# A change to a kernel

A Trainium2 kernel in raw Bass for eight cores. Each change is traced through the code before it is run; then its result is given, and at the end why.

## The inputs

From the reference program:

~~~python
kernel_name = 'mk_seq_preln_d1_jaxref_1024_a85ac7'
def setup_inputs(seed: int = 0):
    np.random.seed(seed)
    _w = jnp.asarray
    def _L0_attn_setup():
        import jax, jax.numpy as jnp
        import numpy as np
        N_HEAD = 16
        key = jax.random.key(seed)
        ks = jax.random.split(key, 5)
        B, T, C = (4, 1024, 1024)
        d = C // N_HEAD
        x = jax.random.normal(ks[0], (B, T, C), dtype=jnp.float32)
        w_attn = jax.random.normal(ks[1], (C, 3 * C), dtype=jnp.float32) * 0.02
        w_proj = jax.random.normal(ks[2], (C, C), dtype=jnp.float32) * 0.02
        embk = 0.02 * jax.random.normal(ks[3], (T, d), dtype=jnp.float32)
        embv = 0.02 * jax.random.normal(ks[4], (T, d), dtype=jnp.float32)
        return {'x': x, 'w_attn': w_attn, 'w_proj': w_proj, 'embk': embk, 'embv': embv}
    _L0_attn_in = _L0_attn_setup()
    def _L0_ffn_setup():
        import jax, jax.numpy as jnp
        import numpy as np
        B, S, D, H, E = (4, 2048, 1024, 2048, 8)
        key = jax.random.key(seed)
        ks = jax.random.split(key, 8)
        scale = 0.02
        return {'x': jax.random.normal(ks[0], (B, S, D), dtype=jnp.float32), 'Wr': jax.random.normal(ks[1], (D, E), dtype=jnp.float32) * scale, 'br': jnp.zeros((E,), dtype=jnp.float32), 'W1': jax.random.normal(ks[2], (E, D, H), dtype=jnp.float32) * scale, 'b1': jnp.zeros((E, H), dtype=jnp.float32), 'W2': jax.random.normal(ks[3], (E, H, D), dtype=jnp.float32) * scale, 'b2': jnp.zeros((E, D), dtype=jnp.float32)}
    _L0_ffn_in = _L0_ffn_setup()
    _d = {
        "L0_attn_x": _L0_attn_in["x"],
        "L0_attn_w_attn": _L0_attn_in["w_attn"],
        "L0_attn_w_proj": _L0_attn_in["w_proj"],
        "L0_attn_embk": _L0_attn_in["embk"],
        "L0_attn_embv": _L0_attn_in["embv"],
        "L0_ffn_Wr": _L0_ffn_in["Wr"],
        "L0_ffn_br": _L0_ffn_in["br"],
        "L0_ffn_W1": _L0_ffn_in["W1"],
        "L0_ffn_b1": _L0_ffn_in["b1"],
        "L0_ffn_W2": _L0_ffn_in["W2"],
        "L0_ffn_b2": _L0_ffn_in["b2"],
    }
    _x0 = _d["L0_attn_x"]
    _d["L0_attn_x"] = jax.random.normal(jax.random.fold_in(jax.random.key(seed), 1), (8, 2048, 1024), dtype=_x0.dtype)
    del _x0
    return _d
~~~

## The kernel

This version passes the check below. Parts that the changes do not touch are left out, as marked.

~~~python
import numpy as np
import ml_dtypes
import concourse.bass as bass
import concourse.mybir as mybir
from concourse.bass_utils import run_bass_kernel_spmd
from concourse.bass import AP
from contextlib import ExitStack
F32 = mybir.dt.float32
U32 = mybir.dt.uint32
I32 = mybir.dt.int32
BF16 = mybir.dt.bfloat16
AF = mybir.ActivationFunctionType
ALU = mybir.AluOpType
AXX = mybir.AxisListType.X
T = 2048
C = 1024
NT = 16
HD = 2048
NE = 8
NEGBIG = -1.0e30
NV = 256
# ... lines 22 to 24 left out
WR = 1280
PAD = 384
# ... lines 27 to 38 stand in the diff
        self.uses = [0] * size
        self.n = 0
# ... lines 41 to 111 left out
def build():
    nc = bass.Bass("TRN2", target_bir_lowering=False)
    x_in = nc.dram_tensor("x", [T, C], F32, kind="ExternalInput").ap()
    w_attn = nc.dram_tensor("w_attn", [C, 3 * C], F32, kind="ExternalInput").ap()
# ... lines 116 to 126 stand in the diff
    pcol_in = nc.dram_tensor("pcol", [128, 2], F32, kind="ExternalInput").ap()
# ... lines 128 to 138 stand in the diff
    stage1 = projection_order()
    stage2 = attention_order()
# ... lines 141 to 143 left out
    grp_no = {}
    for kind, a, b in stage1 + stage2:
        if kind in ("k", "qk"):
            banks.take((kind, a, b))
        elif kind in ("q", "v", "r"):
# ... lines 149 to 154 left out
        elif kind in ("yt", "xt"):
# ... lines 156 to 163 left out
    with ExitStack() as gctx:
        E = gctx.enter_context
        def sem(name):
            return E(nc.semaphore(name))
        eye_sb = E(nc.sbuf_tensor("eye_sb", [128, 128], BF16))
        upper_sb = E(nc.sbuf_tensor("upper_sb", [128, 128], BF16))
        onesm_sb = E(nc.sbuf_tensor("onesm_sb", [128, 128], BF16))
        crow_sb = E(nc.sbuf_tensor("crow_sb", [128, NCROW], F32))
# ... lines 172 to 174 left out
        wr_sb = E(nc.sbuf_tensor("wr_sb", [128, 64], BF16))
        ekr_sb = E(nc.sbuf_tensor("ekr_sb", [128, ND], BF16))
        evf_sb = E(nc.sbuf_tensor("evf_sb", [128, 64], F32))
        st_sb = E(nc.sbuf_tensor("st_sb", [128, 64], F32))
        cst_sb = E(nc.sbuf_tensor("cst_sb", [128, 8], F32))
# ... lines 180 to 184 left out
        s_const = sem("s_const")
        s_ms = sem("s_ms")
# ... lines 187 to 189 left out
        s_xsz = sem("s_xsz")
# ... lines 191 to 202 left out
        s_exp = sem("s_exp")
        s_pw = [sem(f"s_pw{k}") for k in range(4)]
        s_bt = [sem(f"s_bt{k}") for k in range(3)]
        s_av = sem("s_av")
        s_yr = sem("s_yr")
# ... lines 208 to 215 left out
        s_bld = sem("s_bld")
        s_rt = sem("s_rt")
# ... lines 218 to 234 stand in the diff
        with ExitStack() as actx:
            A = actx.enter_context
            q_sb = A(nc.sbuf_tensor("q_sb", [128, NT * XW], BF16))
            pt_sb = A(nc.sbuf_tensor("pt_sb", [128, 3 * 1024], BF16))
            neg_sb = A(nc.sbuf_tensor("neg_sb", [128, 128], BF16))
            evr_sb = A(nc.sbuf_tensor("evr_sb", [128, 8 * 64], BF16))
            A(nc.sbuf_tensor("gap_sb", [128, 128], BF16))
            k_sb = A(nc.sbuf_tensor("k_sb", [128, 8 * T], BF16))
            v_sb = A(nc.sbuf_tensor("v_sb", [128, 16 * C], BF16))
            with ExitStack() as p1:
                B = p1.enter_context
                xnT = B(nc.sbuf_tensor("xnT", [128, 2 * 8 * 512], BF16))
                wqkv_sb = B(nc.sbuf_tensor("wqkv_sb", [128, 8 * 3072], BF16))
# ... lines 248 to 255 stand in the diff
            bt_sb = A(nc.sbuf_tensor("bt_sb", [128, 6 * ND], BF16))
            s_sb = A(nc.sbuf_tensor("s_sb", [128, 2 * T], F32))
            wproj_sb = A(nc.sbuf_tensor("wproj_sb", [128, 8 * C], BF16))
            y_sb = A(nc.sbuf_tensor("y_sb", [128, C], BF16))
            yT_sb = A(nc.sbuf_tensor("yT_sb", [128, C], BF16))
            ps_s = [A(nc.psum_tensor(f"ps_s{k}", [128, 512], F32)) for k in range(4)]
            ps_t = [A(nc.psum_tensor(f"ps_t{k}", [128, 1024], BF16)) for k in range(2)]
# ... lines 263 to 277 stand in the diff
            r16_sb = A(nc.sbuf_tensor("r16_sb", [128, 5 * 16], F32))
            r8_sb = A(nc.sbuf_tensor("r8_sb", [128, 4 * 8], F32))
            cmp_sb = A(nc.sbuf_tensor("cmp_sb", [128, 8 * 23], F32))
            eb_sb = A(nc.sbuf_tensor("eb_sb", [128, 3 * NB], F32))
            pos_sb = A(nc.sbuf_tensor("pos_sb", [128, NT], U32))
            widx_sb = A(nc.sbuf_tensor("widx_sb", [128, NB], U32))
        steps = [(n % 2) * NA + n // 2 for n in range(NB)]
        last_group = max(grp_no, key=grp_no.get)
        N_MS = 9
        N_NEG = NSLOT * 2 * 16
        q_f = q_sb[:].bitcast(F32).tensor
        q_i = q_sb[:].bitcast(I32).tensor
        def xt(i):
            return xt_sb[:, (i % 2) * C:(i % 2 + 1) * C]
# ... lines 292 to 295 left out
        def xn2(i):
            return q_sb[:, i * XW:i * XW + C]
# ... lines 298 to 321 left out
        def key_chunks(v):
            return chunks((v // 16 + 1) * 128)
        def count(u, ring, by=16):
            return by * (u // ring + 1)
        def w1(q, k0, k1):
            return w_sb[:, q * 32768 + k0 * HD:q * 32768 + k1 * HD]
# ... lines 328 to 338 stand in the diff
            return AP(t16.tensor, t16.offset, [t16.ap[0], [1, NT], [0, 8]])
# ... lines 340 to 353 stand in the diff
        def bank_ready(eng, key):
            k, use = bank_of[key]
            eng.wait_ge(s_full[k], use + 1)
            return k
        def tbank_ready(eng, key):
            k, use = tbanks.at[key]
            eng.wait_ge(s_tfull[k], use + 1)
            return k
        def first_stage_over(eng):
# ... lines 363 to 369 stand in the diff
                if t >= 2:
                    sp.wait_ge(s_xn, t - 1)
                sp.dma_start(out=xt(t), in_=x_in[t * 128:(t + 1) * 128, :]).then_inc(s_x[t % 2], 16)
            sp.wait_ge(s_ms, N_MS)
            for n in range(NSLOT * 2):
                sp.dma_start(out=rs[n * 128:(n + 1) * 128, 128 + ND:WR], in_=neg_sb[:]).then_inc(s_neg, 16)
                sp.dma_start(out=rs[n * 128:(n + 1) * 128, 0:128], in_=zero_sb[:, 0:128]).then_inc(s_neg, 16)
            for n in range(NSLOT * 2):
# ... lines 378 to 384 stand in the diff
                if kind in ("rw", "rd", "pw", "bt"):
                    lo, n = first_key(i), (i + 1) * 128
# ... lines 387 to 417 left out
                elif kind == "bt":
# ... lines 419 to 421 left out
                    for hh in range(2):
                        row = ((u % NSLOT) * 2 + hh) * 128
# ... lines 424 to 426 left out
                elif kind == "xl":
# ... lines 428 to 430 left out
                    sp.dma_start(out=xt(i), in_=x_in[i * 128:(i + 1) * 128, :]).then_inc(s_xq[i % 2], 16)
                elif kind == "xst":
# ... lines 433 to 458 stand in the diff
                o = (n % 2) * 32
                act.wait_ge(s_st, 3 * (n + 1))
                act.activation(st_sb[:, o + 16:o + 17], st_sb[:, o + 14:o + 15], AF.Ln, bias=cst_sb[:, 0:1]).then_inc(s_rs, 1)
# ... lines 462 to 485 left out
            for kind, u, b in stage2:
# ... lines 487 to 515 left out
                elif kind == "xt":
                    k = tbank_ready(act, ("xt", u))
                    bank_ready(act, ("proj", u, 1))
                    act.copy(yT_sb[:], ps_t[k][:]).then_inc(s_tfree[k], 1)
# ... lines 520 to 532 stand in the diff
            w = min(8, v // 16 + 1 - 8 * g) * 128
            k = tbank_ready(eng, ("t", key))
            if n >= 3:
                eng.wait_ge(s_av, n - 2)
            copy(pt_sb[:, (n % 3) * 1024:(n % 3) * 1024 + w], ps_t[k][:, 0:w]).then_inc(s_tfree[k], 1)
        def vector_prog(dve):
            dve.memset(cst_sb[:, 0:1], 1e-5).then_inc(s_ms, 1)
            dve.memset(cst_sb[:, 1:2], -0.5).then_inc(s_ms, 1)
            dve.memset(cst_sb[:, 2:3], 0.0).then_inc(s_ms, 1)
            dve.memset(cst_sb[:, 3:4], 0.125).then_inc(s_ms, 1)
            dve.memset(onesm_sb[:], 1.0).then_inc(s_ms, 1)
            dve.memset(zero_sb[:], 0.0).then_inc(s_ms, 1)
            dve.memset(neg_sb[:], NEGBIG).then_inc(s_ms, 1)
            dve.memset(AP(q_sb[:].tensor, C + 4, [[NT * XW, 128], [XW, NT], [1, XW - C - 4]]), 0.0).then_inc(s_ms, 1)
            dve.memset(sum_sb[:], 0.0).then_inc(s_ms, 1)
            dve.memset(fill_sb[:], 0.0).then_inc(s_fill, 1)
            dve.wait_ge(s_fill, 1)
            dve.memset(fill_sb[:, C + 2:C + 4].bitcast(U32), OUT).then_inc(s_fill, 1)
# ... lines 551 to 585 left out
            for kind, u, b in stage2:
                if kind == "qk":
# ... lines 588 to 599 left out
                    if e <= lo:
                        zero = rel(u, -1, 0)
                        bias = AP(zero.tensor, zero.offset, [zero.ap[0], [0, e - a]])
                    else:
                        bias = rel(u, a - lo, e - lo)
# ... lines 605 to 622 left out
                elif kind == "proj":
                    x = xt(u)
                    dve.wait_ge(s_xq[u % 2], 16 * (u // 2 + 1))
                    for dc in range(2):
                        k = bank_ready(dve, ("proj", u, dc))
                        dve.tensor_tensor(x[:, dc * 512:(dc + 1) * 512], ps_s[k][:], x[:, dc * 512:(dc + 1) * 512],
                                          ALU.add).then_inc(s_free[k], 1)
                    bank_done(dve, ("proj", u, 0))
                    bank_done(dve, ("proj", u, 1))
                    norm_stats(NT + u, x)
# ... lines 633 to 640 stand in the diff
                    dve.tensor_tensor(lg_sb[:, u * 8:(u + 1) * 8], ps_s[k][:, 0:8], br_sb[:], ALU.add).then_inc(s_free[k], 1)
            bank_done(dve, ("lg", NT - 1))
# ... lines 643 to 658 left out
            dve.tensor_copy(AP(q_f, 512, [[NT * XW // 2, 128], [XW // 2, NT]]), gate16).then_inc(s_rt, 1)
            dve.tensor_copy(AP(q_i, 513, [[NT * XW // 2, 128], [XW // 2, NT]]), tokid_sb[:]).then_inc(s_rt, 1)
# ... lines 661 to 671 stand in the diff
            c8 = cmp_sb[:, 0:64].rearrange("p (e f) -> p e f", f=8)
            dve.tensor_tensor(c8, AP(nb8.tensor, nb8.offset, [nb8.ap[0], [0, 8], [1, 8]]),
                              low88.rearrange("p (e f) -> p e f", f=8), ALU.mult).then_inc(s_rt, 1)
            dve.wait_ge(s_rt, 15)
            dve.tensor_reduce(end8, c8, axis=AXX, op=ALU.add).then_inc(s_rt, 1)
# ... lines 677 to 683 stand in the diff
            dve.tensor_tensor(lg_sb[:], lg_sb[:], oh_sb[:], ALU.mult).then_inc(s_rt, 1)
            dve.wait_ge(s_rt, 20)
            dve.tensor_reduce(pos16, per_tile(lg_sb[:]), axis=AXX, op=ALU.add).then_inc(s_rt, 1)
# ... lines 687 to 698 left out
            dve.tensor_scalar(wf, same, float(OUT), pcol_sb[:, 0:1], ALU.mult, ALU.add).then_inc(s_rt, 1)
            dve.wait_ge(s_rt, 28)
            dve.scalar_tensor_tensor(widx_sb[:], eb, 128.0, wf, ALU.mult, ALU.add).then_inc(s_rt, 1)
# ... lines 702 to 727 stand in the diff
                if use > 0:
# ... lines 729 to 735 left out
            def transposes(key, src, n):
                k = tbank_free(key)
                for cb in range(n):
                    ins = pe.transpose(ps_t[k][:, cb * 128:(cb + 1) * 128], src[:, cb * 128:(cb + 1) * 128], eye_sb[:])
                ins.then_inc(s_tfull[k], 1)
            pe.wait_ge(s_const, NCONST)
            for kind, g, p in stage1:
# ... lines 743 to 753 left out
                for kk in range(8):
                    xcol = (g % 2) * 4096 + kk * 512
                    if kind == "v":
                        ins = pe.matmul(ps_s[k][:], xnT[:, xcol + (p // 2) * 128:xcol + (p // 2 + 1) * 128],
                                        wqkv_sb[:, kk * 3072 + 2 * C + (p % 2) * 512:kk * 3072 + 2 * C + (p % 2 + 1) * 512],
                                        start=(kk == 0), stop=(kk == 7))
                    else:
                        wcol = kk * 3072 + (C if kind == "k" else 0) + p * 128
                        ins = pe.matmul(ps_s[k][:], wqkv_sb[:, wcol:wcol + 128], xnT[:, xcol:xcol + 512],
# ... lines 763 to 768 left out
            for kind, u, b in stage2:
                if kind == "r":
                    nd = distances(u // 16)
                    a, e = chunks(nd)[b]
                    half = 64 * (u % 2)
# ... lines 774 to 784 left out
                elif kind == "av":
# ... lines 786 to 793 left out
                    for j in range(min(8, i + 1 - 8 * g)):
                        col = (8 * g + j) * C + h * 64
                        ins = pe.matmul(ps_y[h // 8][:, (h % 8) * 64:(h % 8 + 1) * 64], pt_sb[:, o + j * 128:o + (j + 1) * 128],
                                        v_sb[:, col:col + 64], start=(opens and j == 0), stop=False, skip_group_check=True)
                    ins.then_inc(s_av, 1)
                elif kind == "yrel":
# ... lines 800 to 802 left out
                    for j in range(nt):
                        ins = pe.matmul(ps_y[h // 8][:, (h % 8) * 64:(h % 8 + 1) * 64], bt(u)[:, j * 128:(j + 1) * 128],
# ... lines 805 to 810 left out
                elif kind == "proj":
# ... lines 812 to 815 left out
                    for dc in range(2):
                        k = bank_free(("proj", u, dc))
                        for kk in range(8):
                            ins = pe.matmul(ps_s[k][:], yT_sb[:, kk * 128:(kk + 1) * 128],
# ... lines 820 to 825 left out
                elif kind == "lg":
# ... lines 827 to 829 left out
                    for kk in range(8):
                        ins = pe.matmul(ps_s[k][:, 0:8], yT_sb[:, kk * 128:(kk + 1) * 128], wr_sb[:, kk * 8:(kk + 1) * 8],
# ... lines 832 to 835 left out
            for d in range(1, 17):
                ins = pe.matmul(ps_rank[:, d * 8:136], onesm_sb[:], oh_sb[:, 0:(17 - d) * 8],
                                start=False, stop=(d == 16), skip_group_check=True)
            ins.then_inc(s_rank, 1)
            def onehot(n):
                b = steps[n]
                return ohx_sb[:, b * 128:(b + 1) * 128]
# ... lines 843 to 860 stand in the diff
                pe.wait_ge(s_free[k], banks.uses[k])
                pe.wait_ge(s_free[2 + k], rbanks.uses[k])
# ... lines 863 to 890 stand in the diff
            gp.dma_start(out=ekr32[0:64, :], in_=ekr_in).then_inc(s_const, 16)
            gp.dma_start(out=ekr32[64:128, :], in_=ekr_in).then_inc(s_const, 16)
            for j in range(3):
# ... lines 894 to 896 left out
                if j == 0:
                    gp.dma_start(out=evr32.rearrange("p (n d) -> p n d", d=64),
                                 in_=evr_in.rearrange("(n p) d -> p n d", p=128)).then_inc(s_const, 16)
                    gp.dma_start(out=evf_sb[:], in_=AP(evr_in.tensor, 0, [[0, 128], [1, 64]])).then_inc(s_const, 16)
                    gp.dma_start(out=upper_sb[:], in_=upper_in).then_inc(s_const, 16)
                    gp.dma_start(out=crow_sb[:], in_=AP(crow_in.tensor, 0, [[0, 128], [1, NCROW]])).then_inc(s_const, 16)
# ... lines 903 to 912 stand in the diff
            gp.tensor_copy(btab_sb[0:8, :], bt32_sb[0:8, :]).then_inc(s_btab, 1)
            gp.tensor_copy(btab_sb[32:40, :], bt32_sb[32:40, :]).then_inc(s_btab, 1)
            gp.wait_ge(s_btab, 3)
            gp.tensor_tensor(bt32_sb[32:40, :], bt32_sb[32:40, :], btab_sb[32:40, :], ALU.subtract).then_inc(s_btab, 1)
            gp.wait_ge(s_btab, 4)
# ... lines 918 to 941 stand in the diff
                                      q_sb[:, i * XW:(i + 1) * XW].bitcast(I32), None,
# ... lines 943 to 980 stand in the diff
        with nc.Block() as block:
# ... lines 982 to 987 left out
    return nc
# ... lines 989 to 995 stand in the diff
    pcol[32:40, 1] = np.arange(8)
# ... lines 997 to 1002 stand in the diff
        _BUILD_CACHE["nc"] = build()
    return _BUILD_CACHE["nc"]
def kernel(L0_attn_x, L0_attn_w_attn, L0_attn_w_proj, L0_attn_embk, L0_attn_embv,
           L0_ffn_Wr, L0_ffn_br, L0_ffn_W1, L0_ffn_b1, L0_ffn_W2, L0_ffn_b2):
    x = np.ascontiguousarray(np.asarray(L0_attn_x, dtype=np.float32))
    w_attn = np.ascontiguousarray(np.asarray(L0_attn_w_attn, dtype=np.float32))
# ... lines 1009 to 1019 stand in the diff
    evr = np.ascontiguousarray(embv[far_first])
    nc = _get_nc()
    common = dict(w_attn=w_attn, w_proj=w_proj, ekr=ekr, evr=evr,
                  wr=wr, br=br, w1=w1, b1=b1, w2=w2, b2=b2,
# ... lines 1024 to 1027 left out
~~~

## The check

Each version is built for the chip and then run in the instruction-level simulator with its race detector on. The run must end, and the outputs must be finite and agree with the reference within bounds. A version can fail by a data race, a semaphore race, a deadlock, NaN or inf, wrong values, a read of memory that it has not written, or a refusal by the build. The simulator fills memory that was never written with NaN and refuses most reads of bytes that still belong to an earlier tile.

## Change 1, to the kernel above

~~~diff
--- before.py
+++ after.py
@@ -27,12 +27,13 @@
 NSLOT = 8
 R_AHEAD = 10
 Y_LAG = 8
-NB = 23
-NA = 12
+NB = 15
+NA = 8
 XW = 1040
 OUT = 1 << 20
-NCONST = 15 * 16
-NCROW = 8 + 15 + 64 + NB
+NCONST = 13 * 16
+NCROW = 8 + 7 + 64 + NB
+WP = 4
 class Ring:
     def __init__(self, size):
         self.at = {}
@@ -116,11 +117,11 @@
     w_proj = nc.dram_tensor("w_proj", [C, C], F32, kind="ExternalInput").ap()
     ekr_in = nc.dram_tensor("ekr", [64, ND], F32, kind="ExternalInput").ap()
     evr_in = nc.dram_tensor("evr", [ND, 64], F32, kind="ExternalInput").ap()
-    wr_in = nc.dram_tensor("wr", [C, NE], F32, kind="ExternalInput").ap()
+    wr_in = nc.dram_tensor("wr", [128, 64], F32, kind="ExternalInput").ap()
     br_in = nc.dram_tensor("br", [1, NE], F32, kind="ExternalInput").ap()
-    w1_in = nc.dram_tensor("w1", [NE, C, HD], F32, kind="ExternalInput").ap()
-    b1_in = nc.dram_tensor("b1", [NE, HD], F32, kind="ExternalInput").ap()
-    w2_in = nc.dram_tensor("w2", [NE, HD, C], F32, kind="ExternalInput").ap()
+    w1_in = nc.dram_tensor("w1", [NE * 128, 8 * HD], F32, kind="ExternalInput").ap()
+    b1_in = nc.dram_tensor("b1", [NE * 128, 16], F32, kind="ExternalInput").ap()
+    w2_in = nc.dram_tensor("w2", [NE * 128, 16 * C], F32, kind="ExternalInput").ap()
     b2_in = nc.dram_tensor("b2", [NE, C], F32, kind="ExternalInput").ap()
     eye_bf = nc.dram_tensor("eye_bf", [128, 128], BF16, kind="ExternalInput").ap()
     crow_in = nc.dram_tensor("crow", [1, NCROW], F32, kind="ExternalInput").ap()
@@ -128,11 +129,9 @@
     tokid_in = nc.dram_tensor("tokid", [128, NT], I32, kind="ExternalInput").ap()
     upper_in = nc.dram_tensor("upper", [128, 128], BF16, kind="ExternalInput").ap()
     y_out = nc.dram_tensor("y", [T, C], F32, kind="ExternalOutput").ap()
-    w1b = nc.dram_tensor("w1b", [NE * 128, 8 * HD], BF16, kind="Internal").ap()
-    w2b = nc.dram_tensor("w2b", [NE * 128, 16 * C], BF16, kind="Internal").ap()
-    xs_w = nc.dram_tensor("xs", [NB * 128, XW // 2], I32, kind="Internal").ap()
+    xs_w = nc.dram_tensor("xs", [NB * 256, XW // 2], I32, kind="Internal").ap()
     xs = xs_w.bitcast(BF16)
-    btab = nc.dram_tensor("btab", [40, HD + C], BF16, kind="Internal").ap()
+    btab = nc.dram_tensor("btab", [40, C], BF16, kind="Internal").ap()
     x_spill = nc.dram_tensor("x_spill", [T, C], F32, kind="Internal").ap()
     rs = nc.dram_tensor("rs", [NSLOT * 2 * 128, WR], BF16, kind="Internal").ap()
     bm = nc.dram_tensor("bm", [NSLOT * 2 * 128, WR], BF16, kind="Internal").ap()
@@ -218,17 +217,15 @@
         s_rexp = sem("s_rexp")
         s_rank = sem("s_rank")
         s_scat = sem("s_scat")
-        s_wb = sem("s_wb")
         s_wf = [sem(f"s_wf{k}") for k in range(2)]
         s_w1 = [sem(f"s_w1{k}") for k in range(2)]
         s_w2 = [sem(f"s_w2{k}") for k in range(2)]
+        s_b1 = [sem(f"s_b1{k}") for k in range(2)]
         s_xb = [sem(f"s_xb{k}") for k in range(3)]
         s_meta = [sem(f"s_meta{k}") for k in range(4)]
         s_xg = [sem(f"s_xg{k}") for k in range(3)]
         s_h = sem("s_h")
         s_relu = sem("s_relu")
-        s_t = sem("s_t")
-        s_hT = sem("s_hT")
         s_o = sem("s_o")
         s_ev = sem("s_ev")
         s_y = [sem(f"s_y{k}") for k in range(3)]
@@ -248,8 +245,8 @@
                 xn_sb = B(nc.sbuf_tensor("xn_sb", [128, 2 * C], BF16))
                 zero_sb = B(nc.sbuf_tensor("zero_sb", [128, WR // 2], BF16))
                 fill_sb = B(nc.sbuf_tensor("fill_sb", [128, XW], BF16))
-                btab_sb = B(nc.sbuf_tensor("btab_sb", [40, HD + C], BF16))
-                bt32_sb = B(nc.sbuf_tensor("bt32_sb", [40, HD + C], F32))
+                btab_sb = B(nc.sbuf_tensor("btab_sb", [40, C], BF16))
+                bt32_sb = B(nc.sbuf_tensor("bt32_sb", [40, C], F32))
             rel_sb = A(nc.sbuf_tensor("rel_sb", [128, 6 * (PAD + NK)], BF16))
             prv_sb = A(nc.sbuf_tensor("prv_sb", [128, 4 * ND], BF16))
             p_sb = A(nc.sbuf_tensor("p_sb", [128, 2 * 2 * T], BF16))
@@ -263,15 +260,14 @@
             ps_y = [A(nc.psum_tensor(f"ps_y{k}", [128, 512], F32)) for k in range(2)]
         with ExitStack() as fctx:
             A = fctx.enter_context
-            h_sb = A(nc.sbuf_tensor("h_sb", [128, 2 * HD], BF16))
-            hT_sb = A(nc.sbuf_tensor("hT_sb", [128, 2 * HD], BF16))
-            xg_sb = A(nc.sbuf_tensor("xg_sb", [128, 3 * C], F32))
-            o_sb = A(nc.sbuf_tensor("o_sb", [128, 3 * C], F32))
+            hT_sb = A(nc.sbuf_tensor("hT_sb", [128, 2 * 4096], BF16))
+            xg_sb = A(nc.sbuf_tensor("xg_sb", [128, 3 * 2 * C], F32))
             w_sb = A(nc.sbuf_tensor("w_sb", [128, 2 * 32768], BF16))
             ohx_sb = A(nc.sbuf_tensor("ohx_sb", [40, NB * 128], BF16))
-            bias_sb = A(nc.sbuf_tensor("bias_sb", [40, HD + C], BF16))
-            xb_sb = A(nc.sbuf_tensor("xb_sb", [128, 3 * C], BF16))
-            meta_sb = A(nc.sbuf_tensor("meta_sb", [128, 4 * 2], I32))
+            bias_sb = A(nc.sbuf_tensor("bias_sb", [40, C], BF16))
+            b1_sb = A(nc.sbuf_tensor("b1_sb", [128, 2 * 16], F32))
+            xb_sb = A(nc.sbuf_tensor("xb_sb", [128, 3 * 2 * C], BF16))
+            meta_sb = A(nc.sbuf_tensor("meta_sb", [128, 4 * 4], I32))
             d_sb = A(nc.sbuf_tensor("d_sb", [128, 128], F32))
             pr_sb = A(nc.sbuf_tensor("pr_sb", [128, 128], F32))
             oh_sb = A(nc.sbuf_tensor("oh_sb", [128, 128], BF16))
@@ -328,11 +324,18 @@
         def w2(q, m0, m1):
             return w_sb[:, q * 32768 + 16384 + m0 * C:q * 32768 + 16384 + m1 * C]
         def xb(n):
-            return xb_sb[:, (n % 3) * C:(n % 3 + 1) * C]
-        def meta_gate(n):
-            return meta_sb[:, (n % 4) * 2:(n % 4) * 2 + 1].bitcast(F32)
-        def meta_token(n):
-            return meta_sb[:, (n % 4) * 2 + 1:(n % 4) * 2 + 2].bitcast(U32)
+            return xb_sb[:, (n % 3) * 2 * C:(n % 3 + 1) * 2 * C]
+        def hT(n, m):
+            return hT_sb[:, (n % 2) * 4096 + m * 256:(n % 2) * 4096 + (m + 1) * 256]
+        def xg(n, half):
+            o = (n % 3 * 2 + half) * C
+            return xg_sb[:, o:o + C]
+        def meta_gate(n, half):
+            o = (n % 4 * 2 + half) * 2
+            return meta_sb[:, o:o + 1].bitcast(F32)
+        def meta_token(n, half):
+            o = (n % 4 * 2 + half) * 2
+            return meta_sb[:, o + 1:o + 2].bitcast(U32)
         def per_tile(t):
             return t.rearrange("p (i e) -> p i e", e=8)
         def spread_e(t16):
@@ -340,14 +343,14 @@
         def spread_i(t8):
             return AP(t8.tensor, t8.offset, [t8.ap[0], [0, NT], [1, 8]])
         iota8 = crow_sb[:, 0:8]
-        thr15 = crow_sb[:, 8:23]
-        low88 = crow_sb[:, 23:87]
-        bidx = crow_sb[:, 87:87 + NB]
+        thr7 = crow_sb[:, 8:15]
+        low88 = crow_sb[:, 15:79]
+        bidx = crow_sb[:, 79:79 + NB]
         mx16, sum16, gate16, v16, pos16 = [r16_sb[:, k * 16:(k + 1) * 16] for k in range(5)]
         nb8, end8, s8, n8 = [r8_sb[:, k * 8:(k + 1) * 8] for k in range(4)]
         eb, same, wf = [eb_sb[:, k * NB:(k + 1) * NB] for k in range(3)]
-        ps_lg = ps_y[0]
         ps_rank = ps_y[1]
+        ps_o = [ps_t[0][:].bitcast(F32), ps_t[1][:].bitcast(F32), ps_y[0][:], ps_y[1][:]]
         def bank_done(eng, key):
             k, use = bank_of[key]
             eng.wait_ge(s_free[k], use + 1)
@@ -363,7 +366,7 @@
             bank_ready(eng, ("v", 3, 7))
             eng.wait_ge(s_neg, 2 * N_NEG)
             eng.wait_ge(s_zero, N_NEG)
-            eng.wait_ge(s_xsz, 16 * NB)
+            eng.wait_ge(s_xsz, 16 * 2 * NB)
             eng.wait_ge(s_bst, 16)
         def sync_prog(sp):
             for t in range(NT):
@@ -378,7 +381,7 @@
                 sp.dma_start(out=bm[n * 128:(n + 1) * 128, :].rearrange("p (n c) -> p n c", n=2),
                              in_=AP(zero_sb[:].tensor, 0, [[WR // 2, 128], [0, 2], [1, WR // 2]])).then_inc(s_zero, 16)
             sp.wait_ge(s_fill, 2)
-            for b in range(NB):
+            for b in range(2 * NB):
                 sp.dma_start(out=xs_w[b * 128:(b + 1) * 128, :], in_=fill_sb[:].bitcast(I32)).then_inc(s_xsz, 16)
             for kind, u, b in stage2:
                 i = u // 8 if kind in ("rw", "rd", "pw", "bt") else u
@@ -433,26 +436,25 @@
                     bank_done(sp, ("proj", i, 0))
                     bank_done(sp, ("proj", i, 1))
                     sp.dma_start(out=x_spill[i * 128:(i + 1) * 128, :], in_=xt(i)).then_inc(s_spill[i % 2], 16)
-                elif kind == "av" and u == last_group:
-                    sp.wait_ge(s_wb, 16 * 128)
-                    sp.wait_ge(s_av, len(grp_no))
-                    sp.dma_start(out=w1(0, 0, 8), in_=w1b[0:128, :]).then_inc(s_wf[0], 16)
-                    sp.dma_start(out=w2(0, 0, 16), in_=w2b[0:128, :]).then_inc(s_wf[1], 16)
             sp.wait_ge(s_rt, 1)
             sp.wait_ge(s_bst, 16)
             sp.dma_start(out=bias_sb[:], in_=btab).then_inc(s_bld, 16)
             sp.wait_ge(s_scat, 16 * NT)
             for n, b in enumerate(steps):
                 if n >= 4:
-                    sp.wait_ge(s_y[(n - 4) % 3], 16 * ((n - 4) // 3 + 1))
-                sp.dma_start(out=meta_sb[:, (n % 4) * 2:(n % 4 + 1) * 2],
-                             in_=xs_w[b * 128:(b + 1) * 128, C // 2:C // 2 + 2]).then_inc(s_meta[n % 4], 16)
+                    sp.wait_ge(s_y[(n - 4) % 3], 32 * ((n - 4) // 3 + 1))
+                for half in range(2):
+                    row = b * 256 + half * 128
+                    sp.dma_start(out=meta_sb[:, (n % 4 * 2 + half) * 2:(n % 4 * 2 + half) * 2 + 2],
+                                 in_=xs_w[row:row + 128, C // 2:C // 2 + 2]).then_inc(s_meta[n % 4], 16)
                 if n >= 3:
-                    sp.wait_ge(s_h, 4 * (n - 2))
-                sp.dma_start(out=xb(n).rearrange("p (k t) -> p k t", k=8), in_=xs[b * 128:(b + 1) * 128, 0:C],
-                             transpose=True).then_inc(s_xb[n % 3], 16)
+                    sp.wait_ge(s_h, 16 * (n - 2))
+                for half in range(2):
+                    row = b * 256 + half * 128
+                    sp.dma_start(out=xb(n).rearrange("p (k t) -> p k t", k=8)[:, :, half * 128:(half + 1) * 128],
+                                 in_=xs[row:row + 128, 0:C], transpose=True).then_inc(s_xb[n % 3], 16)
             for k in range(3):
-                sp.wait_ge(s_y[k], 16 * ((NB - k + 2) // 3))
+                sp.wait_ge(s_y[k], 32 * ((NB - k + 2) // 3))
         def scalar_prog(act):
             act.wait_ge(s_ms, N_MS)
             def norm_scale(n):
@@ -520,13 +522,14 @@
             act.wait_ge(s_rt, 3)
             act.activation(pr_sb[:], d_sb[:], AF.Exp, bias=cst_sb[:, 2:3]).then_inc(s_rexp, 1)
             for n in range(NB):
-                for c in range(4):
-                    act.wait_ge(s_h, 4 * n + c + 1)
-                    if n >= 2:
-                        act.wait_ge(s_t, 2 * (n - 1))
-                    act.activation(AP(h_sb[:].tensor, (n % 2) * HD + c * 32, [[2 * HD, 128], [128, 16], [1, 32]]),
-                                   ps_s[c][:].rearrange("p (a m) -> p m a", m=16), AF.Relu,
-                                   bias=cst_sb[:, 2:3]).then_inc(s_relu, 1)
+                q = n % 2
+                act.wait_ge(s_b1[q], 16 * (n // 2 + 1))
+                for m in range(16):
+                    act.wait_ge(s_h, 16 * n + m + 1)
+                    if n >= 2 and m == 0:
+                        act.wait_ge(s_o, 4 * (n - 1))
+                    act.activation(hT(n, m), ps_s[m // 2 % 4][:, m % 2 * 256:m % 2 * 256 + 256], AF.Relu,
+                                   bias=b1_sb[:, q * 16 + m:q * 16 + m + 1]).then_inc(s_relu, 1)
         def copy_group(eng, copy, key):
             n = grp_no[key]
             v, g = key
@@ -633,8 +636,7 @@
                 elif kind == "norm":
                     o = (u % 2) * 32
                     dve.wait_ge(s_rs, 2 * (NT + u) + 2)
-                    dve.tensor_scalar(xn2(u).rearrange("p (k a) -> p k a", k=8), xt(u).rearrange("p (a k) -> p k a", k=8),
-                                      st_sb[:, o + 13:o + 14], st_sb[:, o + 15:o + 16],
+                    dve.tensor_scalar(xn2(u), xt(u), st_sb[:, o + 13:o + 14], st_sb[:, o + 15:o + 16],
                                       ALU.subtract, ALU.mult).then_inc(s_xn2, 1)
                 elif kind == "lg":
                     k = bank_ready(dve, ("lg", u))
@@ -661,11 +663,11 @@
             dve.wait_ge(s_rank, 1)
             dve.tensor_copy(n8, ps_rank[:, 128:136]).then_inc(s_rt, 1)
             dve.wait_ge(s_rt, 11)
-            c15 = cmp_sb[:, 0:120].rearrange("p (e k) -> p e k", k=15)
-            dve.tensor_tensor(c15, AP(n8.tensor, n8.offset, [n8.ap[0], [1, 8], [0, 15]]),
-                              AP(thr15.tensor, thr15.offset, [thr15.ap[0], [0, 8], [1, 15]]), ALU.is_gt).then_inc(s_rt, 1)
+            c7 = cmp_sb[:, 0:56].rearrange("p (e k) -> p e k", k=7)
+            dve.tensor_tensor(c7, AP(n8.tensor, n8.offset, [n8.ap[0], [1, 8], [0, 7]]),
+                              AP(thr7.tensor, thr7.offset, [thr7.ap[0], [0, 8], [1, 7]]), ALU.is_gt).then_inc(s_rt, 1)
             dve.wait_ge(s_rt, 12)
-            dve.tensor_reduce(nb8, c15, axis=AXX, op=ALU.add).then_inc(s_rt, 1)
+            dve.tensor_reduce(nb8, c7, axis=AXX, op=ALU.add).then_inc(s_rt, 1)
             dve.wait_ge(s_rt, 13)
             dve.tensor_scalar(nb8, nb8, 1.0, None, ALU.add).then_inc(s_rt, 1)
             dve.wait_ge(s_rt, 14)
@@ -677,7 +679,7 @@
             dve.wait_ge(s_rt, 16)
             dve.tensor_tensor(s8, end8, nb8, ALU.subtract).then_inc(s_rt, 1)
             dve.wait_ge(s_rt, 17)
-            dve.tensor_scalar(s8, s8, 128.0, None, ALU.mult).then_inc(s_rt, 1)
+            dve.tensor_scalar(s8, s8, 256.0, None, ALU.mult).then_inc(s_rt, 1)
             dve.wait_ge(s_rt, 18)
             dve.tensor_tensor(per_tile(lg_sb[:]), per_tile(ps_rank[:, 0:128]), spread_i(s8), ALU.add).then_inc(s_rt, 1)
             dve.wait_ge(s_rt, 19)
@@ -702,26 +704,14 @@
             dve.tensor_scalar(ohx_sb[:].rearrange("p (b t) -> p b t", t=128),
                               AP(eb.tensor, eb.offset, [[3 * NB, 40], [1, NB], [0, 128]]),
                               pcol_sb[0:40, 1:2], None, ALU.is_equal).then_inc(s_rt, 1)
-            def out_rows(n):
-                for dc in range(2):
-                    dve.wait_ge(s_o, 2 * n + dc + 1)
-                    if dc == 0:
-                        dve.wait_ge(s_xg[n % 3], 16 * (n // 3 + 1))
-                        if n >= 3:
-                            dve.wait_ge(s_y[n % 3], 16 * (n // 3))
-                    cols = slice((n % 3) * C + dc * 512, (n % 3) * C + (dc + 1) * 512)
-                    dve.scalar_tensor_tensor(o_sb[:, cols], ps_y[dc][:], meta_gate(n), xg_sb[:, cols],
-                                             ALU.mult, ALU.add).then_inc(s_ev, 1)
             for n in range(NB):
-                if n >= 1:
-                    out_rows(n - 1)
-                for hf in range(2):
-                    dve.wait_ge(s_t, 2 * n + hf + 1)
-                    if n >= 2:
-                        dve.wait_ge(s_o, 2 * (n - 1))
-                    dve.tensor_copy(hT_sb[:, (n % 2) * HD + hf * 1024:(n % 2) * HD + (hf + 1) * 1024],
-                                    ps_t[hf][:]).then_inc(s_hT, 1)
-            out_rows(NB - 1)
+                dve.wait_ge(s_xg[n % 3], 32 * (n // 3 + 1))
+                for half in range(2):
+                    for dc in range(2):
+                        dve.wait_ge(s_o, 4 * n + 2 * half + dc + 1)
+                        o = xg(n, half)[:, dc * 512:(dc + 1) * 512]
+                        dve.scalar_tensor_tensor(o, ps_o[2 * half + dc], meta_gate(n, half), o,
+                                                 ALU.mult, ALU.add).then_inc(s_ev, 1)
         def tensor_prog(pe):
             def bank_free(key):
                 k, use = bank_of[key]
@@ -843,18 +833,19 @@
             def second(n):
                 q = n % 2
                 if n == 0:
-                    pe.wait_ge(s_wf[1], 16)
+                    pe.wait_ge(s_wf[1], 16 * WP)
                 else:
-                    pe.wait_ge(s_w2[q], 16 * ((n + 1) // 2))
-                pe.wait_ge(s_hT, 2 * n + 2)
-                for dc in range(2):
-                    if n >= 1:
-                        pe.wait_ge(s_ev, 2 * (n - 1) + dc + 1)
-                    for m in range(16):
-                        pe.matmul(ps_y[dc][:], hT_sb[:, (n % 2) * HD + m * 128:(n % 2) * HD + (m + 1) * 128],
-                                  w2(q, m, m + 1)[:, dc * 512:(dc + 1) * 512], start=(m == 0), stop=False)
-                    pe.matmul(ps_y[dc][:], onehot(n), bias_sb[:, HD + dc * 512:HD + (dc + 1) * 512],
-                              start=False, stop=True).then_inc(s_o, 1)
+                    pe.wait_ge(s_w2[q], 16 * WP * ((n + 1) // 2))
+                pe.wait_ge(s_relu, 16 * n + 16)
+                for half in range(2):
+                    for dc in range(2):
+                        if n >= 1:
+                            pe.wait_ge(s_ev, 4 * (n - 1) + 2 * half + dc + 1)
+                        for m in range(16):
+                            pe.matmul(ps_o[2 * half + dc], hT(n, m)[:, half * 128:(half + 1) * 128],
+                                      w2(q, m, m + 1)[:, dc * 512:(dc + 1) * 512], start=(m == 0), stop=False)
+                        pe.matmul(ps_o[2 * half + dc], onehot(n), bias_sb[:, dc * 512:(dc + 1) * 512],
+                                  start=False, stop=True).then_inc(s_o, 1)
             pe.wait_ge(s_rt, 30)
             pe.wait_ge(s_bld, 16)
             for k in range(2):
@@ -863,28 +854,20 @@
             for n in range(NB):
                 q = n % 2
                 if n == 0:
-                    pe.wait_ge(s_wf[0], 16)
+                    pe.wait_ge(s_wf[0], 16 * WP)
                 else:
-                    pe.wait_ge(s_w1[q], 16 * ((n + 1) // 2))
-                pe.wait_ge(s_xb[n % 3], 16 * (n // 3 + 1))
-                for c in range(4):
-                    if n >= 1:
-                        pe.wait_ge(s_relu, 4 * (n - 1) + c + 1)
+                    pe.wait_ge(s_w1[q], 16 * WP * ((n + 1) // 2))
+                pe.wait_ge(s_xb[n % 3], 32 * (n // 3 + 1))
+                for m in range(16):
+                    if m % 2 == 0 and 16 * n + m >= 8:
+                        pe.wait_ge(s_relu, 16 * n + m - 6)
                     for kk in range(8):
-                        pe.matmul(ps_s[c][:], xb(n)[:, kk * 128:(kk + 1) * 128],
-                                  w1(q, kk, kk + 1)[:, c * 512:(c + 1) * 512], start=(kk == 0), stop=False)
-                    pe.matmul(ps_s[c][:], onehot(n), bias_sb[:, c * 512:(c + 1) * 512],
-                              start=False, stop=True).then_inc(s_h, 1)
+                        ins = pe.matmul(ps_s[m // 2 % 4][:, m % 2 * 256:m % 2 * 256 + 256],
+                                        w1(q, kk, kk + 1)[:, m * 128:(m + 1) * 128],
+                                        xb(n)[:, kk * 256:(kk + 1) * 256], start=(kk == 0), stop=(kk == 7))
+                    ins.then_inc(s_h, 1)
                 if n >= 1:
                     second(n - 1)
-                pe.wait_ge(s_relu, 4 * n + 4)
-                for hf in range(2):
-                    if n >= 1:
-                        pe.wait_ge(s_hT, 2 * (n - 1) + hf + 1)
-                    for m in range(8 * hf, 8 * hf + 8):
-                        ins = pe.transpose(ps_t[hf][:, (m % 8) * 128:(m % 8 + 1) * 128],
-                                           h_sb[:, (n % 2) * HD + m * 128:(n % 2) * HD + (m + 1) * 128], eye_sb[:])
-                    ins.then_inc(s_t, 1)
             second(NB - 1)
         def gpsimd_prog(gp):
             gp.dma_start(out=eye_sb[:], in_=eye_bf).then_inc(s_const, 16)
@@ -903,10 +886,9 @@
                     gp.dma_start(out=pcol_sb[:], in_=pcol_in).then_inc(s_const, 16)
                     gp.dma_start(out=tokid_sb[:], in_=tokid_in).then_inc(s_const, 16)
                     gp.dma_start(out=br_sb[:], in_=AP(br_in.tensor, 0, [[0, 128], [1, NE]])).then_inc(s_const, 16)
-                    gp.dma_start(out=wr_sb[:], in_=AP(wr_in.tensor, 0, [[64, 128], [1, 64]])).then_inc(s_const, 16)
+                    gp.dma_start(out=wr_sb[:], in_=wr_in).then_inc(s_const, 16)
                     for r in (0, 32):
-                        gp.dma_start(out=bt32_sb[r:r + 8, 0:HD], in_=b1_in).then_inc(s_const, 16)
-                        gp.dma_start(out=bt32_sb[r:r + 8, HD:HD + C], in_=b2_in).then_inc(s_const, 16)
+                        gp.dma_start(out=bt32_sb[r:r + 8, :], in_=b2_in).then_inc(s_const, 16)
             gp.memset(btab_sb[:], 0.0).then_inc(s_btab, 1)
             gp.wait_ge(s_btab, 1)
             gp.wait_ge(s_const, NCONST)
@@ -918,24 +900,21 @@
             gp.tensor_copy(btab_sb[32:40, :], bt32_sb[32:40, :]).then_inc(s_btab, 1)
             gp.wait_ge(s_btab, 5)
             gp.dma_start(out=btab, in_=btab_sb[:]).then_inc(s_bst, 16)
-            def weights_to_bf16(c0, c1):
-                for c in range(c0, c1):
-                    gp.dma_start(out=AP(w1b.tensor, c * 128 * HD, [[HD, 128], [1, HD]]),
-                                 in_=AP(w1_in.tensor, c * 128 * HD, [[HD, 128], [1, HD]])).then_inc(s_wb, 16)
-                    gp.dma_start(out=AP(w2b.tensor, c * 128 * HD, [[HD, 128], [1, HD]]),
-                                 in_=AP(w2_in.tensor, c * 128 * HD, [[HD, 128], [1, HD]])).then_inc(s_wb, 16)
-            bank_ready(gp, ("q", 3, 0))
             first_stage_over(gp)
             for k in range(8):
                 gp.dma_start(out=wproj_sb[:, k * C:(k + 1) * C], in_=w_proj[k * 128:(k + 1) * 128, :]).then_inc(s_wp, 16)
-            for i in range(16):
-                for h in range(0, 16, 4):
-                    gp.wait_ge(s_exp, 16 * i + h + 1)
-                    weights_to_bf16(4 * i + h // 4, 4 * i + h // 4 + 1)
-            reg_sorted = gp.to_reg(NB * 128 - 1)
+            bank_ready(gp, ("qk", NV - 1, len(key_chunks(NV - 1)) - 1))
+            for k in range(WP):
+                gp.dma_start(out=w1(0, 8 // WP * k, 8 // WP * (k + 1)), in_=w1_in[0:128, 16384 // WP * k:16384 // WP * (k + 1)]
+                             ).then_inc(s_wf[0], 16)
+            gp.wait_ge(s_av, len(grp_no))
+            for k in range(WP):
+                gp.dma_start(out=w2(0, 16 // WP * k, 16 // WP * (k + 1)), in_=w2_in[0:128, 16384 // WP * k:16384 // WP * (k + 1)]
+                             ).then_inc(s_wf[1], 16)
+            reg_sorted = gp.to_reg(NB * 256 - 1)
             reg_expert = gp.to_reg(NE * 128 - 1)
             reg_token = gp.to_reg(T - 1)
-            gp.wait_ge(s_xsz, 16 * NB)
+            gp.wait_ge(s_xsz, 16 * 2 * NB)
             gp.wait_ge(s_rt, 22)
             for i in range(NT):
                 gp.indirect_dma_start(xs_w, bass.IndirectOffsetOnAxis(pos_sb[:, i:i + 1], 0),
@@ -943,38 +922,49 @@
                                       bounds_check=reg_sorted, oob_is_err=False).then_inc(s_scat, 16)
             def weights1(n):
                 b = steps[n]
-                gp.indirect_dma_start(w1(n % 2, 0, 8), None, w1b, bass.IndirectOffsetOnAxis(widx_sb[:, b:b + 1], 0),
-                                      bounds_check=reg_expert, oob_is_err=False).then_inc(s_w1[n % 2], 16)
+                for k in range(WP):
+                    gp.indirect_dma_start(w1(n % 2, 8 // WP * k, 8 // WP * (k + 1)), None, w1_in,
+                                          bass.IndirectOffsetOnAxis(widx_sb[:, b:b + 1], 0), element_offset=16384 // WP * k,
+                                          bounds_check=reg_expert, oob_is_err=False).then_inc(s_w1[n % 2], 16)
             def weights2(n):
                 b = steps[n]
-                gp.indirect_dma_start(w2(n % 2, 0, 16), None, w2b, bass.IndirectOffsetOnAxis(widx_sb[:, b:b + 1], 0),
-                                      bounds_check=reg_expert, oob_is_err=False).then_inc(s_w2[n % 2], 16)
+                for k in range(WP):
+                    gp.indirect_dma_start(w2(n % 2, 16 // WP * k, 16 // WP * (k + 1)), None, w2_in,
+                                          bass.IndirectOffsetOnAxis(widx_sb[:, b:b + 1], 0), element_offset=16384 // WP * k,
+                                          bounds_check=reg_expert, oob_is_err=False).then_inc(s_w2[n % 2], 16)
+            def biases1(n):
+                b = steps[n]
+                gp.indirect_dma_start(b1_sb[:, n % 2 * 16:n % 2 * 16 + 16], None, b1_in,
+                                      bass.IndirectOffsetOnAxis(widx_sb[:, b:b + 1], 0),
+                                      bounds_check=reg_expert, oob_is_err=False).then_inc(s_b1[n % 2], 16)
             def rows_out(n):
-                gp.wait_ge(s_ev, 2 * n + 2)
-                gp.indirect_dma_start(y_out, bass.IndirectOffsetOnAxis(meta_token(n), 0),
-                                      o_sb[:, (n % 3) * C:(n % 3 + 1) * C], None,
-                                      bounds_check=reg_token, oob_is_err=False).then_inc(s_y[n % 3], 16)
+                for half in range(2):
+                    gp.wait_ge(s_ev, 4 * n + 2 * half + 2)
+                    gp.indirect_dma_start(y_out, bass.IndirectOffsetOnAxis(meta_token(n, half), 0), xg(n, half), None,
+                                          bounds_check=reg_token, oob_is_err=False).then_inc(s_y[n % 3], 16)
             gp.wait_ge(s_rt, 29)
-            gp.wait_ge(s_wb, 16 * 128)
-            gp.wait_ge(s_yr, NV)
+            biases1(0)
+            biases1(1)
             weights1(1)
             weights2(1)
             gp.wait_ge(s_scat, 16 * NT)
             for k in range(2):
                 gp.wait_ge(s_spill[k], 16 * NT // 2)
             for n in range(NB):
-                gp.wait_ge(s_meta[n % 4], 16 * (n // 4 + 1))
+                gp.wait_ge(s_meta[n % 4], 32 * (n // 4 + 1))
                 if n >= 3:
-                    gp.wait_ge(s_ev, 2 * (n - 2))
-                gp.indirect_dma_start(xg_sb[:, (n % 3) * C:(n % 3 + 1) * C], None, x_spill,
-                                      bass.IndirectOffsetOnAxis(meta_token(n), 0),
-                                      bounds_check=reg_token, oob_is_err=False).then_inc(s_xg[n % 3], 16)
+                    gp.wait_ge(s_y[n % 3], 32 * (n // 3))
+                for half in range(2):
+                    gp.indirect_dma_start(xg(n, half), None, x_spill, bass.IndirectOffsetOnAxis(meta_token(n, half), 0),
+                                          bounds_check=reg_token, oob_is_err=False).then_inc(s_xg[n % 3], 16)
                 if n + 2 < NB:
-                    gp.wait_ge(s_h, 4 * (n + 1))
+                    gp.wait_ge(s_h, 16 * (n + 1))
                     weights1(n + 2)
+                    gp.wait_ge(s_relu, 16 * (n + 1))
+                    biases1(n + 2)
                 if n >= 1:
                     if n + 1 < NB:
-                        gp.wait_ge(s_o, 2 * n)
+                        gp.wait_ge(s_o, 4 * n)
                         weights2(n + 1)
                     rows_out(n - 1)
             rows_out(NB - 1)
@@ -989,7 +979,7 @@
 def _host_consts():
     bf = ml_dtypes.bfloat16
     eye = np.eye(128, dtype=np.float32).astype(bf)
-    crow = np.concatenate([np.arange(8) - 8, 128 * np.arange(1, 16), np.tril(np.ones((8, 8))).reshape(-1),
+    crow = np.concatenate([np.arange(8) - 8, 256 * np.arange(1, 8), np.tril(np.ones((8, 8))).reshape(-1),
                            np.arange(NB)]).astype(np.float32)[None]
     pcol = np.stack([np.arange(128), np.full(128, -1)], axis=1).astype(np.float32)
     pcol[0:8, 1] = np.arange(8)
@@ -997,6 +987,9 @@
     tokid = (np.arange(NT)[None] * 128 + np.arange(128)[:, None]).astype(np.int32)
     upper = np.triu(np.ones((128, 128), dtype=np.float32), 1).astype(bf)
     return dict(eye_bf=eye, crow=crow, pcol=pcol, tokid=tokid, upper=upper)
+def by_partition(w, n):
+    w = np.asarray(w, dtype=np.float32)
+    return np.ascontiguousarray(w.reshape(w.shape[0], n, 128, w.shape[2]).transpose(0, 2, 1, 3).reshape(w.shape[0] * 128, -1))
 _BUILD_CACHE = {}
 def _get_nc():
     if "nc" not in _BUILD_CACHE:
@@ -1009,11 +1002,11 @@
     w_proj = np.ascontiguousarray(np.asarray(L0_attn_w_proj, dtype=np.float32))
     embk = np.asarray(L0_attn_embk, dtype=np.float32)
     embv = np.asarray(L0_attn_embv, dtype=np.float32)
-    wr = np.ascontiguousarray(np.asarray(L0_ffn_Wr, dtype=np.float32))
+    wr = by_partition(np.asarray(L0_ffn_Wr)[None], C // 128)
     br = np.ascontiguousarray(np.asarray(L0_ffn_br, dtype=np.float32).reshape(1, NE))
-    w1 = np.ascontiguousarray(np.asarray(L0_ffn_W1, dtype=np.float32))
-    b1 = np.ascontiguousarray(np.asarray(L0_ffn_b1, dtype=np.float32))
-    w2 = np.ascontiguousarray(np.asarray(L0_ffn_W2, dtype=np.float32))
+    w1 = by_partition(L0_ffn_W1, C // 128)
+    b1 = by_partition(np.asarray(L0_ffn_b1)[:, :, None], HD // 128)
+    w2 = by_partition(L0_ffn_W2, HD // 128)
     b2 = np.ascontiguousarray(np.asarray(L0_ffn_b2, dtype=np.float32))
     far_first = ND - 1 - np.arange(ND)
     ekr = np.ascontiguousarray(embk[far_first].T)
~~~

### Trace

1. Hunks in order.
- Constants: NB 15, NA 8, NCONST 13*16, NCROW 94, WP 4.
- DRAM: wr, w1, b1, w2 arrive by partition in F32; w1b and w2b go; xs has NB*256 rows; btab has C columns.
- Semaphores: s_wb, s_t, s_hT go; s_b1 comes.
- SBUF: btab_sb and bt32_sb shrink; h_sb and o_sb go; hT_sb, xg_sb, xb_sb, meta_sb double; b1_sb is new.
- Views: hT, xg and meta views by half; ps_o over ps_t and ps_y.
- SP: 30 fills of xs, two metas and two transposes a step.
- ACT: 16 Relu per step from half banks of ps_s into hT with a bias column.
- DVE: c7 thresholds, xn2 unpermuted, gate and residual in place in xg.
- PE: first matmul transposed, 16 m tiles; second over four banks.
- GpSimd: direct casting loads, indirect loads in WP pieces, biases1, rows_out by half.
- Host: by_partition, 256-row thresholds.

2. Counts. The constant loads lose two b1 DMAs, so 15 becomes 13. NCROW 8+7+64+15 = 94; bidx starts at 79 = 8+7+64. `nb8` is 1 plus the thresholds exceeded; with 2048 tokens and 8 experts the sum is at most 8+7 = 15 blocks, which is NB. `steps` gives 0, 8, 1, 9, ..., 14, 7: every block once.

3. Layout. q_sb 33280 + pt_sb 6144 + neg_sb 256 + evr_sb 1024 + gap_sb 256 = 40960. The later set has hT_sb 16384 + xg_sb 24576 = 40960, so w_sb still starts where k_sb starts. w1(0) covers k_sb and w2(0) covers v_sb. Does the early load overwrite live keys? GpSimd waits on the last `qk` bank, and matmuls complete in order; for w2 it waits `s_av, len(grp_no)`. Both close. The second half of w_sb is loaded after `gp.wait_ge(s_rt, 29)`, which follows the last logits, hence all attention matmuls; the dropped `s_yr` wait is covered.

4. Weight semaphores. Step 0 waits s_wf 64 against 4 pieces of 16. Step 1 waits s_w1[1] 64, step 2 s_w1[0] 64, step 3 s_w1[1] 128. weights1(3) is issued after s_h 32, hence after step 1 consumed its 64, so no mixed fill. s_b1[0] is 16 for step 0 and 32 for step 2. Casting loads are issued from GpSimd, which is the engine the cast needs.
   biases1(0) uses widx column 0, which the old code never loaded. Whether that column is suppressed as `same` lies in left-out lines; it stays open.

5. Meta, xg, y. Step 3 waits s_y[0] 32, met by rows_out(0) issued in iteration 1. Meta for step 4 waits the same, and rows_out(0) has then finished reading its tokens. The last waits: NB 15 gives five steps per slot, 32*5 = 160, and (15-k+2)//3 is 5 for each k. No cycle appears.

6. First matmul and Relu. PE for n=0: m=0 writes `ps_s[0]` columns 0:256, then increments s_h to 1. m=1 writes `ps_s[0]` columns 256:512. The wait is `if m % 2 == 0 and 16 * n + m >= 8`, so m=1 has no wait and m=0..7 of step 0 have none.
   ACT for m=0: `act.wait_ge(s_h, 16 * n + m + 1)`, so s_h >= 1, then reads `ps_s[0]` columns 0:256. Is that read ordered against the eight matmuls of m=1 in the same bank? ACT waits for m=0 only, and PE waits for nothing. At m=8 the wait is s_relu 2, which covers reuse of bank 0 but not the pair inside it.
   A [128, 512] F32 tensor is exactly one 2 KiB bank, and both accesses span all four quadrants. The Trainium skill's PSUM page states that a TensorE write and a ScalarE read in one bank and quadrant collide even on disjoint columns, and must be guarded by bank. Nothing guards them here. The old code gave each `c` its own bank, so the fault is new.

7. Middle trip, n=7, m=5: bank 2, columns 256:512. At m=4 PE waited s_relu 110, which is Relu 109 and earlier; Relu of m=4 (number 116 of the count from 0) runs as m=5 is written. The same overlap recurs on the last step, for each even m.

8. Accumulation inside the shared bank: `start` at m=1 clears bits of the bank, but m=0 has already finished its group, so its data stay. The values alone would be right.

9. Second matmul. `ps_o[2 * half + dc]` are four different banks; each is written after `s_ev` 4(n-1)+2*half+dc+1. DVE reads a bank after its own s_o. ps_t was last written for the yt and xt transposes and copied to yT_sb before the proj and lg matmuls; ps_rank is read before s_rt 30. That part closes.
   hT reuse: ACT for n>=2 waits s_o 4(n-1), that is second(n-2) finished. Closed.

10. Padding rows. A token OUT is out of bounds, so the gather skips that xg row, yet DVE reads `o` in the whole tile. Formerly xg lay inside q_sb, all written. Now slot 2, half 1 is bytes 36864..40960, whose last 256 are gap_sb, an unnamed tensor that no printed line writes. Step 2 takes block 1; where its second half has padding, 64 columns are read that were never written, giving NaN on the way. This depends on token counts, but most counts leave padding there. The scatter skips those rows, so y itself stays finite.

11. Other operands. Transposes of [128, 1024] into a strided 2-byte SBUF view come from SP alone, one stream. The Relu bias is a [128, 1] F32 column. The unpermuted xn2 matches wr and w1 by partition: row k*128+p goes to partition p, chunk k.

12. Weighing. The earliest fault is in step 0 of the expert loop: ACT reads one half of a ps_s bank while PE writes the other half, unordered on every schedule. The unwritten gap bytes come two steps later and depend on routing. The forecast is a PSUM bank conflict, with the unwritten read as the second candidate should bank conflicts be judged by bytes alone.

Verdict before the run: it fails with a data race (chance of passing: 13 in 100).

### Result

The version failed with a data race.

~~~text
PsumBankConflict: PSUM bank conflict (core 0): Activation READ(ps_s0) and the earlier PE WRITE(ps_s0) both use PSUM bank 0, partitions 0-31, and nothing orders them: the earlier instruction is PE instruction #8609 and engine Activation is only synchronized with PE instructions through #8601.
Prior Instruction I-20969 :  PE Matmult out=[dt.float32@ps_s0_set+256:[[512, 128], [1, 256]]] in=[dt.bfloat16@xb_sb_set+1792:[[6144, 128], [1, 256]], dt.bfloat16@w_sb_set+14464:[[65536, 128], [1, 128]]] start_tensor_calc=False stop_tensor_calc=True tile_size=(128, 128) tile_position=(0, 0)  update:S[s_h]++1
Current Instruction I-5273 : ACT Activation out=[dt.bfloat16@hT_sb_set:[[8192, 128], [1, 256]]] in=[dt.float32@ps_s0_set:[[512, 128], [1, 256]], dt.float32@b1_sb_set:[[32, 128], [1, 1]], 1, 0] func=ActivationFunctionType.Relu  update:S[s_relu]++1
~~~

## Trying a fix

Step 6 found it: PE #8609 is the m=1 Matmult into `ps_s0` from column 256, while Activation, reading from column 0, is ordered only through #8601, the end of m=0. ACT must await the pair. Step 10's unwritten `gap_sb` columns get a memset too.

~~~diff
--- before.py
+++ after.py
@@ -236,5 +236,5 @@
             neg_sb = A(nc.sbuf_tensor("neg_sb", [128, 128], BF16))
             evr_sb = A(nc.sbuf_tensor("evr_sb", [128, 8 * 64], BF16))
-            A(nc.sbuf_tensor("gap_sb", [128, 128], BF16))
+            gap_sb = A(nc.sbuf_tensor("gap_sb", [128, 128], BF16))
             k_sb = A(nc.sbuf_tensor("k_sb", [128, 8 * T], BF16))
             v_sb = A(nc.sbuf_tensor("v_sb", [128, 16 * C], BF16))
@@ -280,5 +280,5 @@
         steps = [(n % 2) * NA + n // 2 for n in range(NB)]
         last_group = max(grp_no, key=grp_no.get)
-        N_MS = 9
+        N_MS = 10
         N_NEG = NSLOT * 2 * 16
         q_f = q_sb[:].bitcast(F32).tensor
@@ -526,5 +526,5 @@
                 act.wait_ge(s_b1[q], 16 * (n // 2 + 1))
                 for m in range(16):
-                    act.wait_ge(s_h, 16 * n + m + 1)
+                    act.wait_ge(s_h, 16 * n + m // 2 * 2 + 2)
                     if n >= 2 and m == 0:
                         act.wait_ge(s_o, 4 * (n - 1))
@@ -549,4 +549,5 @@
             dve.memset(AP(q_sb[:].tensor, C + 4, [[NT * XW, 128], [XW, NT], [1, XW - C - 4]]), 0.0).then_inc(s_ms, 1)
             dve.memset(sum_sb[:], 0.0).then_inc(s_ms, 1)
+            dve.memset(gap_sb[:], 0.0).then_inc(s_ms, 1)
             dve.memset(fill_sb[:], 0.0).then_inc(s_fill, 1)
             dve.wait_ge(s_fill, 1)
~~~

Both Relus of a pair now follow both matmul groups, and PE's wait for 16n+m-6 already holds the next pair until both have read the bank, so no cycle arises. The new memset is the tenth increment of `s_ms`, matching N_MS, and initializes the last 64 F32 columns of xg. The remaining risk is in later expert steps, such as widx column 0 or a hidden reuse order, which the first failure may have masked. Chance of passing: 66 in 100.

The patched version passed the check.

In the simulator (it was not run on a chip), the run confirms that awaiting both halves before either Relu orders the bank: a cure, by real order. It gives up the overlap of an even Relu with the odd tile's matmuls. The `gap_sb` memset rests on step 10, whose count of writers sees printed lines only; no run tested that hunk alone, so its need is not proven.

## Why change 1 failed

The rule is from the Trainium skill's PSUM page: a TensorE write and a ScalarE read of one bank and quadrant collide even at disjoint columns, so the guard goes by bank. Before the change each `c` had its own bank, with one s_h and one s_relu handshake per bank.

A chip would be harmed wherever the accesses overlap: the page reports error 1004 and wrong read data. Not run there.

The trace in hindsight. The forecast was right. Step 6 decided it, naming the bank, the missing PE wait at m=1 and the ACT wait of 1; step 7's 110 and 116 recount correctly.

Step 9 on ps_t and step 3 on the order of the `qk` keys rest partly on left-out lines. Step 10's "most counts leave padding there" is a guess about routing; its bytes 36864..40960 and 64 columns recount. The patched version writes those columns first; no run shows the unwritten read failing alone. The pass also shows, in the simulator only, that `biases1(0)`, which step 4 left open and the patched version keeps, did no harm there.

To carry over. When a change packs two matmul outputs into the same quadrants of one PSUM bank, check that the reader of the first half and the second half's matmuls are ordered, in either direction: the reader waits for those matmuls, as in the patch, or they wait for the reader. The PSUM page guards by bank and quadrant, not by columns.
